# A change to a kernel

A Trainium2 kernel in raw Bass. Each change is traced through the code before it is run; then its result is given, and at the end why.

## The inputs

From the reference program:

~~~python
kernel_name = 'mk_flamingo_gated_d2_seqx_r4_f0cb65'
~~~

The reference program's inputs, by name, type and shape:

~~~text
x: float32 [16, 100, 256]
ctx_1024: float32 [16, 361, 256]
mask_Bx1xSxS2_bk1: bool [16, 1, 100, 361]
g_xattn: float32 [2]
g_ffn: float32 [2]
L0_xattn_Wq: float32 [256, 256]
L0_xattn_bq: float32 [256]
L0_xattn_Wk: float32 [256, 256]
L0_xattn_bk: float32 [256]
L0_xattn_Wv: float32 [256, 256]
L0_xattn_bv: float32 [256]
L0_xattn_Wo: float32 [256, 256]
L0_xattn_bo: float32 [256]
L0_ffn_W_gate_router: float32 [256, 8]
L0_ffn_expert_bias: float32 [8]
L0_ffn_Wg: float32 [8, 256, 192]
L0_ffn_Wu: float32 [8, 256, 192]
L0_ffn_Wd: float32 [8, 192, 256]
L0_ffn_Wg_s: float32 [256, 192]
L0_ffn_Wu_s: float32 [256, 192]
L0_ffn_Wd_s: float32 [192, 256]
L1_xattn_W_q: float32 [256, 256]
L1_xattn_W_k: float32 [256, 256]
L1_xattn_W_v: float32 [256, 256]
L1_xattn_W_o: float32 [256, 256]
L1_xattn_b_o: float32 [256]
L1_ffn_gate_W: float32 [8, 256]
L1_ffn_gate_b: float32 [8]
L1_ffn_wi_W: float32 [1024, 256]
L1_ffn_wi_b: float32 [1024]
L1_ffn_wo_W: float32 [256, 1024]
L1_ffn_wo_b: float32 [256]
L1_ffn_lora_A: float32 [8, 4, 256]
L1_ffn_lora_B: float32 [8, 1024, 4]
~~~

## The kernel

This version passes the check below. Parts that the changes do not touch are left out, as marked.

~~~python
import concourse.bass as bass
from concourse import mybir
from contextlib import ExitStack
F32 = mybir.dt.float32
F32R = mybir.dt.float32r
BF16 = mybir.dt.bfloat16
U8 = mybir.dt.uint8
U32 = mybir.dt.uint32
I32 = mybir.dt.int32
ALU = mybir.AluOpType
ACT = mybir.ActivationFunctionType
AX = mybir.AxisListType
B, S, S2, D, H = 16, 100, 361, 256, 16
HD = D // H
P = 128
KT = D // P
# ... lines 17 to 63 left out
def build(nc, io, out):
    ctx = ExitStack()
    with ctx:
# ... lines 67 to 70 left out
        def dram(name, shape, dt):
            return nc.dram_tensor(name, shape, dt, kind="Internal").ap()
        ps = ctx.enter_context(nc.psum_tensor("ps", [P, 8, 512], F32))
# ... lines 74 to 76 left out
        w_attn = [{n: sb(f"w{n}{l}", [P, KT, D]) for n in "qko"} for l in range(2)]
# ... lines 78 to 101 left out
        s_wa = [{n: sem(f"attn0_w{n}") for n in "kqvo"}, {n: s_wa1 for n in "kqvo"}]
# ... lines 103 to 108 left out
        Q0, F0, Q1, F1N = range(4)
# ... lines 110 to 118 left out
        AN = ("k_ready", "k1", "k_rest1", "k2", "k3", "v_ready", "v_copied", "bias", "biasT", "s_ready", "max",
# ... lines 120 to 126 left out
        IB = B // 2
# ... lines 128 to 143 left out
        STATS = {Q0: 0, F0: B, F1N: 2 * B}
# ... lines 145 to 206 left out
        for l in range(2):
            w_attn[l]["v"] = T[f"wv{l}"]
# ... lines 209 to 235 left out
        before = asb("before", [S, 2, E])
# ... lines 237 to 281 left out
        def loaded(l, n):
            if n % 2:
                return 16 * NLOAD * (l * IB + n // 2 + 1)
            return 16 * (NST * (l + 1) + NLOAD * (l * (IB - 1) + n // 2))
        def keys_stored(l, n):
            return 16 * NPIECE * (l * (IB - 1 + n % 2) + n // 2 + n % 2)
# ... lines 288 to 299 left out
        START = 1
# ... lines 301 to 307 left out
        def _(sp):
            def ctx_load(l, n, p, fresh):
# ... lines 310 to 313 left out
                sp.dma_start(cT[p][:, :, 0:S2], io["ctxT"][n]).then_inc(d["ctx"][p], 16)
            def mask_load(n, p, fresh):
# ... lines 316 to 318 left out
                sp.dma_start(masku[p][:, :], io["mask"][n]).then_inc(s_mask[p], 16)
                sp.dma_start(maskTu[p][:, :, :], io["maskT"][n]).then_inc(s_mask[p], 16)
            def k_store(l, n):
# ... lines 322 to 325 left out
                for j in range(NPIECE):
                    if j == 0:
                        sp.wait_ge(a["k1"], START + KT * (n + 1))
                    elif j == 1:
# ... lines 330 to 346 left out
            def queries_split(l, g, part):
# ... lines 348 to 350 left out
                elif part == 1:
# ... lines 352 to 354 left out
            def first_keys(l, part):
# ... lines 356 to 358 left out
                elif part == 1:
# ... lines 360 to 387 left out
            def x_load(g):
                sp.dma_start(x_sb[:, g * GB:(g + 1) * GB, :],
                             io["x"][g * GB:(g + 1) * GB].rearrange("b s d -> s b d")).then_inc(s_x[g], 16)
            def small_vectors():
                sp.dma_start(bvT[:, :], io["L0_xattn_bv"]).then_inc(s_const, 16)
                sp.dma_start(bo_b[0][:, :], io["L0_xattn_bo"].partition_broadcast(S)).then_inc(s_const, 16)
                sp.dma_start(bo_b[1][:, :], io["L1_xattn_b_o"].partition_broadcast(S)).then_inc(s_const, 16)
                sp.dma_start(gates[:, 0:2], io["g_xattn"].partition_broadcast(P)).then_inc(s_const, 16)
                sp.dma_start(gates[:, 2:4], io["g_ffn"].partition_broadcast(P)).then_inc(s_const, 16)
                sp.dma_start(iota8[:, :], io["iota8"].partition_broadcast(S)).then_inc(s_const, 16)
                sp.dma_start(ebias[:, :], io["L0_ffn_expert_bias"].partition_broadcast(S)).then_inc(s_const, 16)
                sp.dma_start(gb_b[:, :], io["L1_ffn_gate_b"].partition_broadcast(S)).then_inc(s_const, 16)
                sp.dma_start(wob[:, :], io["L1_ffn_wo_b"]).then_inc(s_const, 16)
                sp.dma_start(tri[:, :], io["tri"]).then_inc(s_const, 16)
                sp.dma_start(regions[:, :], io["regions"].partition_broadcast(S)).then_inc(s_const, 16)
                sp.dma_start(tabc[:, :], io["tabc"].partition_broadcast(S)).then_inc(s_const, 16)
                sp.dma_start(Wr[:, :, :], io["L0_ffn_W_gate_router"].rearrange("(k p) e -> p k e", p=P)).then_inc(s_const, 16)
            def expert_up(e, w):
                src = ("L0_ffn_Wg", "L0_ffn_Wu")[w]
                sp.dma_start(Wgu[:, bass.ds(1 + e, 1), :, w * F:(w + 1) * F],
                             io[src][e].rearrange("(k p) f -> p k f", p=P)).then_inc(s_wf[0], 16)
            def expert_down(e, c):
                sp.dma_start(Wd[:, bass.ds(1 + e, 1), c, :],
                             io["L0_ffn_Wd"][e].rearrange("(c p) d -> c p d", p=FH)[c]).then_inc(s_wf[0], 16)
            def shared_weights():
                for w, src in enumerate(("L0_ffn_Wg_s", "L0_ffn_Wu_s")):
                    sp.dma_start(Wgu[:, 0, :, w * F:(w + 1) * F], io[src].rearrange("(k p) f -> p k f", p=P)).then_inc(s_wf[0], 16)
                for c in range(2):
                    sp.dma_start(Wd[:, 0, c, :], io["L0_ffn_Wd_s"][c * FH:(c + 1) * FH]).then_inc(s_wf[0], 16)
            def later_weights():
                for n in "kqvo":
                    sp.dma_start(w_attn[1][n][:, :, :], io[f"L1_xattn_W_{n}"].rearrange("(k p) n -> p k n", p=P)).then_inc(s_wa[1][n], 16)
                sp.dma_start(WgA[:, :, 0:E1 * R1], io["loraAT"].rearrange("(k p) n -> p k n", p=P)).then_inc(s_wf[1], 16)
                sp.dma_start(WgA[:, :, E1 * R1:GA], io["gateT"].rearrange("(k p) n -> p k n", p=P)).then_inc(s_wf[1], 16)
                sp.dma_start(wib[:, :], io["L1_ffn_wi_b"]).then_inc(s_wf[1], 16)
# ... lines 423 to 426 left out
            def inner_weights(c):
                k, h = c // 2, slice(c % 2 * F1 // 2, (c % 2 + 1) * F1 // 2)
                sp.dma_start(wiT[:, k, h], io["wiT"][k * P:(k + 1) * P, h]).then_inc(s_wf[1], 16)
# ... lines 430 to 436 left out
            def outer_weights(c):
                t = 2 * c
                sp.dma_start(woT[:, t:t + 2, :], io["woT"].rearrange("(t p) n -> p t n", p=P)[:, t:t + 2, :]).then_inc(s_wf[1], 16)
            def step(l, b, u, i, has_ctx, has_k, weights=None):
                if has_ctx:
                    ctx_load(l, b + 3, 1 - u, False)
                if l == 1 and u == 0 and 2 <= b <= 12:
                    q_store(l, b // 2 + 1)
                if has_k:
                    k_load(l, b + 2, 0)
                    q_load(l, b + 2, 0)
                    if l == 0 and b == 0:
                        q_store(l, 3)
                    if l == 0 and weights is not None:
                        expert_up(weights, u)
                        expert_down(weights, u)
                    if l == 1 and 8 <= b < 12:
                        inner_weights(b - 8)
                    if l == 1 and b == 12:
                        outer_weights(0)
                        outer_weights(1)
                    max_load(l, b + 1, 1 - u)
                    sp.wait_ge(sd["mload"][1 - u], 16 * (i + u + 1))
                    sp.sem_inc(s_held, 1)
                    k_load(l, b + 2, 1)
                    q_load(l, b + 2, 1)
                    if l == 1 and b == 13:
                        outer_weights(2)
                        outer_weights(3)
                        for r in range(LPROD):
                            sp.dma_start(BT[r * LR:(r + 1) * LR, :], io["loraBT"]).then_inc(s_wf[1], 16)
                if l == 0 and has_ctx:
                    mask_load(b + 3, 1 - u, False)
                if has_ctx:
                    k_store(l, b + 3)
            def attn(l):
                if l == 0:
                    x_load(0)
                    ctx_load(l, 0, 0, True)
                    mask_load(0, 0, True)
                    x_load(1)
# ... lines 478 to 483 stand in the diff
                    restore_rows(l)
                first_keys(l, 0)
                if l == 0:
                    x_load(2)
                    mask_load(1, 1, True)
                first_keys(l, 1)
                first_keys(l, 2)
                first_queries(l, 0)
# ... lines 492 to 497 stand in the diff
                for half in range(2):
# ... lines 499 to 507 stand in the diff
                if l == 0:
                    mask_load(2, 0, False)
                    q_store(l, 2)
                else:
                    q_store(l, 1)
                for n in range(B - 4):
                    step(l, n, n % 2, n // 2 + l * IB, True, True, n // 2)
                for b in range(B - 4, B - 2):
                    step(l, b, b % 2, b // 2 + l * IB, b + 3 < B, True)
                    if l == 0 and b == B - 4:
                        for e in range(B // 2 - 2, E):
                            for w in range(2):
                                expert_up(e, w)
                                expert_down(e, w)
                        shared_weights()
                max_load(l, B - 1, 1)
            attn(0)
            def zero_fill():
                sp.wait_ge(s0["tab"], START + 3)
                for e in range(E):
                    r = nc.values_load(pad_row[0:1, e:e + 1], engines=(mybir.EngineType.SP,), min_val=0, max_val=E * REGION - ZROWS,
                                       skip_runtime_bounds_check_because=COUNTED_ROWS)
                    sp.dma_start(scr_x[bass.ds(r, ZROWS)].rearrange("(p j) d -> p j d", p=ZPART),
                                 bc(yt[0][0:ZPART, :].unsqueeze(1), [ZPART, ZROWS // ZPART, D])).then_inc(s_zero, 16)
            def rows_load(i):
                if i >= 3:
                    sp.wait_ge(s0["xT"], START + i - 2)
                r = nc.values_load(x_row[0:1, i:i + 1], engines=(mybir.EngineType.SP,), min_val=0, max_val=E * REGION - TM,
                                   skip_runtime_bounds_check_because=COUNTED_ROWS)
                sp.dma_start(xg[i % 3][:, :], scr_x[bass.ds(r, TM)]).then_inc(s_xg[i % 3], 16)
            def rows_store(i):
                sp.wait_ge(s0["y_copied"], START + i + 1)
                sp.dma_start(scr_y[i * TM:(i + 1) * TM], yt[i % 2][:, :]).then_inc(s_yst[i % 2], 16)
            sp.wait_ge(sa[0]["x"], START + B)
            ctx_load(1, 0, 0, True)
            ctx_load(1, 1, 1, True)
# ... lines 544 to 562 left out
        def _(pool):
# ... lines 564 to 571 left out
            def norm(p, g):
                t = slice(g * GB, (g + 1) * GB)
                pool.wait_ge(sn["mv"], START + B * p + GB * (g + 1))
                nc.gpsimd.tensor_scalar(var_eps[:, t], mean_var[:, t, 1], EPS, None, ALU.add).then_inc(sn["veps"], 1)
                pool.wait_ge(sn["veps"], START + NORMS[p] + g + 1)
                nc.gpsimd.tensor_tensor(rstd[:, t], var_eps[:, t], neg_half[:, t], ALU.pow).then_inc(sn["rstd"], 1)
# ... lines 578 to 598 left out
                a = sa[l]
                pool.wait_ge(a["k2"], START + n + 1)
                nc.gpsimd.tensor_tensor(kp[:, 2, :, :], kr[:, :, :], kp[:, 1, :, :], ALU.subtract).then_inc(a["k3"], 1)
            def add_bias(l, g):
                pool.wait_ge(s_bo, 5)
                pool.wait_ge(sn["xn"], START + B * 2 * l + GB * (g + 1))
                t = slice(g * GB, (g + 1) * GB)
                nc.gpsimd.tensor_tensor(x_sb[:, t, :], x_sb[:, t, :], bc(gbo[l][:, :].unsqueeze(1), [S, GB, D]),
                                        ALU.add).then_inc(s_xb, 1)
            def add_bias_pair(j):
                pool.wait_ge(sn["xn"], START + B * Q1 + 2 * j + 2)
                t = slice(2 * j, 2 * j + 2)
                nc.gpsimd.tensor_tensor(x_sb[:, t, :], x_sb[:, t, :], bc(gbo[1][:, :].unsqueeze(1), [S, 2, D]),
                                        ALU.add).then_inc(s_xb, 1)
            def split_pair(j):
                u = j % 2
                q = sq[u]
                pool.wait_ge(q["q2"], START + JQ + j // 2 + 1)
                nc.gpsimd.tensor_tensor(qp[u][:, 2, :, 0:2 * S], qr[u][:, :, 0:2 * S], qp[u][:, 1, :, 0:2 * S],
                                        ALU.subtract).then_inc(q["q3"], 1)
            def gather(b):
                p = b % SLOTS
                if b >= SLOTS:
                    pool.wait_ge(s_comb, 2 * (b - SLOTS + 1))
                for j in range(2):
                    nc.gpsimd.indirect_dma_start(yg[:, p, j, :], None, scr_y,
                                                 bass.IndirectOffsetOnAxis(yposi[:, j, b:b + 1], 0)).then_inc(s_gat[p], 16)
            def attn(l):
                def split_q(g):
                    u = g % 2
                    q = sq[u]
                    pool.wait_ge(q["q2"], START + l * JQ + g // 2 + 1)
                    nc.gpsimd.tensor_tensor(qp[u][:, 2, :, :], qr[u][:, :, :], qp[u][:, 1, :, :], ALU.subtract).then_inc(q["q3"], 1)
                if l == 0:
                    norm(Q0, 0)
                    k3(l, 0)
# ... lines 635 to 643 stand in the diff
                    k3(l, 2)
                    split_q(2)
                    biasT_(1, 1, True)
                    split_q(3)
                else:
                    pool.wait_ge(s0["rt"], START + routed(NPAIR) + NROWS)
                    for p in range(2):
                        pool.wait_ge(s_yst[p], 16 * NT // 2)
                    for b in range(SLOTS):
                        gather(b)
                    for p in range(2):
                        nc.gpsimd.memset(V1[p][:, :, :, HD:HD + 1], 1.0).then_inc(s_vones, 1)
                    norm_pair(Q1, 0)
                    gather(3)
                    k3(l, 0)
                    split_pair(0)
                    gather(4)
                    norm_pair(Q1, 1)
                    k3(l, 1)
                    gather(5)
                    k3(l, 2)
                    split_pair(1)
                    norm_pair(Q1, 2)
                    gather(6)
                    gather(7)
                    for j in range(2):
                        add_bias_pair(j)
                    for n in range(B - 3):
                        if n + 8 < B:
                            gather(n + 8)
                        if n % 2 == 1 and n <= 11:
                            add_bias_pair((n + 3) // 2)
                            split_pair((n + 3) // 2)
                        k3(l, n + 3)
                        if n % 2 == 1 and n <= 9:
                            norm_pair(Q1, (n + 5) // 2)
# ... lines 680 to 695 left out
                if l == 1:
                    for g in range(GE):
                        norm(F1N, g)
# ... lines 699 to 722 left out
            norm(F1N, GE)
        @block.scalar
        def _(act):
            w0 = [w_attn[0][n] for n in "kqv"]
            act.dma_start(w0[0][:, :, :], io["L0_xattn_Wk"].rearrange("(k p) n -> p k n", p=P)).then_inc(s_wa[0]["k"], 16)
            act.dma_start(w0[1][:, :, :], io["L0_xattn_Wq"].rearrange("(k p) n -> p k n", p=P)).then_inc(s_wa[0]["q"], 16)
            act.dma_start(ident[:, :], io["ident"]).then_inc(s_ident, 16)
            act.dma_start(bk[0][:, :], io["L0_xattn_bk"]).then_inc(s_ident, 16)
            act.dma_start(bq4[0][:, :], io["L0_xattn_bq"]).then_inc(s_ident, 16)
            act.dma_start(w0[2][:, :, :], io["L0_xattn_Wv"].rearrange("(k p) n -> p k n", p=P)).then_inc(s_wa[0]["v"], 16)
# ... lines 733 to 735 left out
            def norm(p, g):
                act.wait_ge(sn["xnT"], START + GB + B * p + GB * (g + 1))
                bank = NBANKS[p][g]
                nc.scalar.activation(xT[:, :, g * GT:(g + 1) * GT], ps[:, bank:bank + KT, 0:GT], ACT.Copy).then_inc(sn["xT"], 1)
# ... lines 740 to 764 left out
            def scale_q(l):
                act.wait_ge(s_wa[l]["q"], WATTN[l])
                nc.scalar.activation(w_attn[l]["q"][:, :, :], w_attn[l]["q"][:, :, :], ACT.Copy, scale=SCALE).then_inc(s_wq[l], 1)
# ... lines 768 to 791 left out
            def split_first(l):
                act.wait_ge(s_wa[l]["v"], WATTN[l])
                nc.scalar.activation(wvh[:, :, :], w_attn[l]["v"][:, :, :], ACT.Copy).then_inc(sc_hi, 1)
                ctx_high(l, 0, 0, l * IB)
            def k_first(l, n, m):
                a, d = sa[l], sd
                if m == 0 and n == 1:
                    for half in range(KT):
                        act.wait_ge(d["kload"][half][0], loaded(l, 0))
                elif m == 0 and n > 1:
                    act.wait_ge(d["kst"][(n - 1) % 2], keys_stored(l, n - 1))
                elif m == 0 and l == 1:
                    act.wait_ge(d["kst"][(B - 1) % 2], keys_stored(0, B - 1))
                act.wait_ge(a["k_ready"], START + KT * n + m + 1)
                nc.scalar.activation(kp[:, 0, m, :], ps[:, 4 + m, 0:S2], ACT.Identity, bias=bk[l][:, m:m + 1]).then_inc(a["k1"], 1)
            def first_keys(l, part):
# ... lines 808 to 810 left out
                elif part == 1:
# ... lines 812 to 817 left out
            def k_second(l, n):
                a = sa[l]
                act.wait_ge(a["k_rest1"], START + KT * (n + 1))
                nc.scalar.activation(kp[:, 1, :, :], kr[:, :, :], ACT.Copy).then_inc(a["k2"], 1)
# ... lines 822 to 853 left out
            def step(l, b, u, i, has_o, has_k, has_2, has_b):
# ... lines 855 to 872 left out
                if not has_b:
# ... lines 874 to 876 left out
                    else:
                        high(s1, *EARLY[1][:2])
                        norm(F1N, 0)
# ... lines 880 to 882 left out
                if not has_b and l == 1:
                    norm(F1N, 1)
                if has_k:
                    k_first(l, b + 3, 0)
                exps(l, b, 3, (0,))
                if has_b:
                    copy_max(l, b + 1, (u, i + 1), 7)
                exps(l, b, 3, (1, 2))
                if has_k:
                    k_first(l, b + 3, 1)
                if has_k:
                    k_second(l, b + 3)
                if l == 0 and not has_b:
                    high_piece(3)
                copy_o(l, b)
            def attn(l):
                if l == 1:
                    act.wait_ge(s0["lg"], START + 2)
                    act.wait_ge(s_scat, 16 * 2 * B)
                if l == 0:
                    scale_q(l)
                for m in range(KT):
                    k_first(l, 0, m)
                if l == 0:
                    norm(Q0, 0)
                else:
                    norm_pair(Q1, 0)
                k_second(l, 0)
                if l == 0:
                    q_first(l, 0)
                    q_second(l, 0)
                    act.wait_ge(s_setup, NSETUP)
                    split_first(0)
                    norm(Q0, 1)
                    for part in range(NPIECE):
                        first_keys(l, part)
                else:
                    first_keys(l, 0)
                    first_keys(l, 1)
                    pair_first(0, 7)
                    act.wait_ge(s_vones, NKEPT + 2)
                    pair_second(0)
# ... lines 925 to 940 stand in the diff
                    norm(Q0, 2)
                k_first(l, 2, 0)
                if l == 1:
                    norm_pair(Q1, 1)
                k_first(l, 2, 1)
                if l == 0:
                    norm(Q0, GE)
                k_second(l, 2)
                if l == 0:
                    q_first(l, 2)
                    act.wait_ge(s_const, NCONST)
                    nc.scalar.activation(gates[:, :], gates[:, :], ACT.Tanh).then_inc(s_gates, 1)
                else:
                    pair_first(1, 7)
                copy_max(l, 0, (1, IB) if l else None, 0)
                act.wait_ge(s_gates, 2)
                nc.scalar.activation(ahead[:, :], gates[:, 0:1], ACT.Exp)
                if l == 0:
                    q_second(l, 2)
                    q_first(l, 3)
                    q_second(l, 3)
                else:
                    pair_second(1)
                step(l, 0, 0, l * IB, False, True, True, True)
                step(l, 1, 1, l * IB, True, True, True, True)
                for n in range(2, B - 4):
                    step(l, n, n % 2, n // 2 + l * IB, True, True, True, True)
                for b in range(B - 4, B):
                    if b == B - 1:
                        if l == 0:
                            act.wait_ge(s_wf[0], 16 * NWF0)
                            high_piece(0)
                            high_piece(1)
                        else:
                            act.wait_ge(s_wf[1], 16 * NWF1)
                            high(s1, *EARLY[0][:2])
                    step(l, b, b % 2, b // 2 + l * IB, True, b + 3 < B, b + 2 < B, b + 1 < B)
# ... lines 978 to 980 left out
                else:
                    norm(F1N, 2)
# ... lines 983 to 1023 left out
            def items(a, b):
# ... lines 1025 to 1027 left out
                for n in range(a - 1, b + 1):
# ... lines 1029 to 1047 left out
                    if n == NI - 7:
                        split_first(1)
                        ctx_high(1, 1, 1, IB)
# ... lines 1051 to 1062 left out
            def group1(g, first, last):
                for i in range(NFT1):
# ... lines 1065 to 1069 left out
                    if first and i == 4:
                        norm(F1N, GE)
# ... lines 1072 to 1086 left out
        def _(dve):
# ... lines 1088 to 1101 left out
            def norm(p, g):
                dve.wait_ge(sn["rstd"], START + NORMS[p] + g + 1)
                if p > 0:
                    dve.wait_ge(sa[p // 2]["x"], START + GB * (g + 1))
                for t in range(GB):
                    b = g * GB + t
                    dve.wait_ge(sn["xnT"], START + B * p + b + 1)
                    nc.vector.tensor_scalar(xn[:, t, :], x_sb[:, b, :], mean_var[:, b, 0:1], rstd[:, b:b + 1],
                                            ALU.subtract, ALU.mult).then_inc(sn["xn"], 1)
            def norm_pair(p, j, rows=(0, 1)):
# ... lines 1112 to 1119 left out
                for t in rows:
# ... lines 1121 to 1123 left out
                    elif b >= B - GB:
# ... lines 1125 to 1134 left out
            def q_rest(l, g):
                u, j = g % 2, g // 2
                q = sq[u]
                dve.wait_ge(q["q3"], START + l * JQ + j)
                for m in range(KT):
                    dve.wait_ge(q["q1"], START + KT * (l * JQ + j) + m + 1)
                    nc.vector.scalar_tensor_tensor(qr[u][:, m, :], ps[:, QBANK[g] + m, 0:GT], bq4[l][:, m:m + 1], qp[u][:, 0, m, :],
                                                   ALU.add, ALU.subtract).then_inc(q["rest1"], 1)
# ... lines 1143 to 1158 left out
            def route_part(j, k):
# ... lines 1160 to 1166 left out
                elif k == 1:
# ... lines 1168 to 1170 left out
                elif k == 2:
                    dve.wait_ge(r, START + base)
                    nc.vector.tensor_tensor(bsc[:, bs, :], sc[:, bs, :], bc(ebias[:, :].unsqueeze(1), sh), ALU.add).then_inc(r, 1)
                elif k == 3:
# ... lines 1175 to 1178 left out
                elif k == 4:
# ... lines 1180 to 1183 left out
                elif k == 5:
                    dve.wait_ge(r, START + base + 3)
                    nc.vector.tensor_copy(ixf[:, bs, :], ix8[:, bs, 0:2]).then_inc(r, 1)
                elif k < 8:
# ... lines 1188 to 1190 left out
                elif k == 8:
                    dve.wait_ge(r, START + base + 6)
                    nc.vector.tensor_tensor(wsel[:, bs, :], oh[:, 0, bs, :], oh[:, 1, bs, :], ALU.add).then_inc(r, 1)
                elif k == 9:
# ... lines 1195 to 1199 left out
                elif k == 10:
# ... lines 1201 to 1210 left out
            def position_part(j, k):
# ... lines 1212 to 1217 left out
                elif k == 1:
# ... lines 1219 to 1315 left out
            def wv_low(l):
                dve.wait_ge(sc_hi, v_parts(l, -1))
                nc.vector.tensor_tensor(wvl[l][:, :, :], w_attn[l]["v"][:, :, :], wvh[:, :, :].bitcast(F32),
# ... lines 1319 to 1325 left out
            def k_rest(l, n, m):
# ... lines 1327 to 1330 left out
                nc.vector.scalar_tensor_tensor(kr[:, m, :], ps[:, 4 + m, 0:S2], bk[l][:, m:m + 1], kp[:, 0, m, :],
                                               ALU.add, ALU.subtract).then_inc(a["k_rest1"], 1)
# ... lines 1333 to 1380 left out
            def between(l, b, u, h):
# ... lines 1382 to 1386 left out
                if l == 0 and u == 1 and b >= 5:
                    if h < 5:
                        route_part((b - 5) // 2, h)
                    elif 7 <= h < 13:
# ... lines 1391 to 1393 left out
                if l == 0 and u == 0 and b >= 6:
                    if h == 5:
                        place_pair((b - 6) // 2)
                    elif 6 <= h < 9:
# ... lines 1398 to 1425 left out
            def step(l, b, u, i, has_o, has_k, has_2, has_b):
                if l == 0 and not has_b:
                    last_step0(b)
                    return
                for h in range(H):
                    if has_b:
                        maxima(l, b + 1, 1 - u, h, h + 1, SBANKS)
                    between(l, b, u, h)
                    if has_o and h == 2:
                        divide(l, b - 1)
                    if has_o and h == 8:
                        add_attention(l, b - 1)
                if has_b:
                    split_max(l, b + 1)
                if has_k:
                    k_rest(l, b + 3, 0)
                if has_2:
                    ctx_low(l, b + 2, u)
                if has_k:
                    k_rest(l, b + 3, 1)
                if has_o:
                    stats(2 * l + 1, b - 1, sa[l]["x"], b)
                if l == 0 and u == 0 and b >= 2:
                    stats_end(F0, b - 2, b)
                if l == 1 and b + 6 < B:
                    combine(b + 6)
                    if u == 1:
                        pair_stats((b + 5) // 2)
            def attn(l):
                if l == 0:
                    stats_x(0)
                    norm(Q0, 0)
                    k_rest(l, 0, 0)
                    stats_x(1)
                    k_rest(l, 0, 1)
                    q_rest(l, 0)
# ... lines 1462 to 1472 stand in the diff
                        k_rest(l, 0, m)
                    ctx_low(1, 0, 0)
                    pair_rest(0, 7)
                    combine(2)
                    combine(3)
                    pair_stats(1)
                    for m in range(KT):
                        k_rest(l, 1, m)
                ctx_low(l, 1, 1)
                if l == 0:
                    stats_x(3)
                maxima(l, 0, 0, 0, 4, SBANKS0)
                if l == 0:
                    norm(Q0, GE)
                maxima(l, 0, 0, 4, 6, SBANKS0)
                k_rest(l, 2, 0)
                if l == 1:
                    norm_pair(Q1, 1)
                maxima(l, 0, 0, 6, 9, SBANKS0)
                k_rest(l, 2, 1)
                maxima(l, 0, 0, 9, H, SBANKS0)
                split_max(l, 0)
                if l == 1:
                    pair_rest(1, 7)
                if l == 1:
                    combine(4)
                    combine(5)
                    pair_stats(2)
                else:
                    q_rest(l, 2)
                    dve.wait_ge(s_const, NCONST)
                    nc.vector.tensor_copy(onT[:, :, :], bc(bvT[:, :].unsqueeze(2), [P, KT, S])).then_inc(s_bo, 1)
                    q_rest(l, 3)
                    dve.wait_ge(s_gates, 2)
                    fold_biases()
                step(l, 0, 0, l * IB, False, True, True, True)
                if l == 0:
                    dve.wait_ge(s_xb, NG)
                step(l, 1, 1, l * IB, True, True, True, True)
                for n in range(2, B - 4):
                    step(l, n, n % 2, n // 2 + l * IB, True, True, True, True)
                for b in range(B - 4, B):
                    if l == 1 and b == B - 1:
                        norm(F1N, 0)
                    step(l, b, b % 2, b // 2 + l * IB, True, b + 3 < B, b + 2 < B, b + 1 < B)
                    if l == 1 and b == B - 3:
                        stats_end(F1N, 0, GE * GB)
                if l == 1:
                    norm(F1N, 1)
                    norm(F1N, 2)
# ... lines 1523 to 1551 left out
            def stats_x(g):
# ... lines 1553 to 1555 left out
                stats_end(Q0, g * GB, (g + 1) * GB)
# ... lines 1557 to 1657 left out
            def group1(g, first, last):
                for i in range(NFT1):
# ... lines 1660 to 1662 left out
                    if first and i == 1:
                        norm(F1N, GE)
# ... lines 1665 to 1677 left out
        def _(pe):
# ... lines 1679 to 1683 left out
            def norm(p, g):
                banks = NBANKS[p]
                before = [j for j in range(g) if banks[j] == banks[g]]
                if before:
                    pe.wait_ge(sn["xT"], START + NORMS[p] + before[-1] + 1)
                for t in range(GB):
                    pe.wait_ge(sn["xn"], START + B * p + GB * g + t + 1)
                    rows = xn[:, t, :]
                    for k in range(KT):
                        x = nc.tensor.transpose(ps[:, banks[g] + k, t * S:(t + 1) * S],
                                                rows[:, k * P:(k + 1) * P], ident[0:S, 0:S])
                    x.then_inc(sn["xnT"], 1)
# ... lines 1696 to 1724 left out
            def project_pair(j, bank):
# ... lines 1726 to 1729 left out
                for m in range(KT):
                    for k in range(KT):
                        x = mm(ps[:, bank, m * 2 * S:(m + 1) * 2 * S], w_attn[1]["q"][:, k, m * P:(m + 1) * P],
                               xT[:, k, 2 * j * S:2 * (j + 1) * S], start=k == 0, stop=k == KT - 1)
                x.then_inc(q["ready"], 1)
            def project_q(l, g, m):
                q = sq[g % 2]
                if m == 0:
                    pe.wait_ge(sn["xT"], START + (NG if g == 2 else g + 1))
                    if g == 3:
                        pe.wait_ge(sq[0]["rest1"], START + KT * JQ * (l + 1))
                for k in range(KT):
                    x = mm(ps[:, QBANK[g] + m, 0:GT], w_attn[l]["q"][:, k, m * P:(m + 1) * P],
                           xT[:, k, g * GT:(g + 1) * GT], start=k == 0, stop=k == KT - 1)
                x.then_inc(q["ready"], 1)
            def logits(l, g):
                s, w, n = s1, WgA, GA
                if g == 0:
                    pe.wait_ge(s_wf[1], 16 * NWF1)
                pe.wait_ge(sn["xT"], START + NORMS[2 * l + 1] + g + 1)
                if g == 2:
                    pe.wait_ge(s["lg_copied"], START + g - 1)
                elif g < 2:
                    pe.wait_ge(sa[l]["v_copied"], START + 2 * B)
                for k in range(KT):
                    x = mm(ps[0:n, LBANK[g], 0:GT], w[:, k, :], xT[:, k, g * GT:(g + 1) * GT], start=k == 0, stop=k == KT - 1)
                x.then_inc(s["lgT"], 1)
            def turn_logits(l, part):
                s, n = s1, GA
                g0, g1 = PARTS[part]
                pe.wait_ge(s["lg_copied"], START + g1)
                for b in range(g0 * GB, g1 * GB):
                    c = (b - g0 * GB) * n
                    x = nc.tensor.transpose(ps[0:S, 6 + part, c:c + n], lgT[0:n, b * S:(b + 1) * S], ident[0:n, 0:n])
                x.then_inc(s["lg"], 1)
            def project_k(l, n, p, idx, m, ks=range(KT)):
                a, d = sa[l], sd
                if m == 0 and 0 in ks:
                    pe.wait_ge(d["ctx"][p], 16 * (idx + 1))
                if 0 not in ks:
                    pass
                elif n > 1:
# ... lines 1772 to 1781 stand in the diff
                if KT - 1 in ks:
                    x.then_inc(a["k_ready"], 1)
            def project_v(l, n, p, t, k, last_k):
                a = sa[l]
                if t != 1 and k == 0:
                    if last_k is None:
                        pe.wait_ge(a["v_copied"], START + 2 * (n - 1) + t // 2 + 1)
                    else:
                        pe.wait_ge(a["k_rest1"], START + KT * last_k + t // 2 + 1)
                if t == 0 and k == 0:
                    pe.wait_ge(sc_lo, v_parts(l, n))
                rows = slice(t * P, (t + 1) * P)
                x = split_mm(ps[:, 4 + t // 2, (t % 2) * D:(t % 2 + 1) * D], (cTh[p][:, k, rows], cTl[p][:, k, rows]),
                             (wvh[:, k, :], wvl[l][:, k, :]), k == 0, k == KT - 1)
                if t > 0 and k == KT - 1:
                    x.then_inc(a["v_ready"], 1)
            def score(l, n, p, h, banks):
                a = sa[l]
                if not isinstance(n, int) or H * n + h >= len(banks):
                    pe.wait_ge(a["max"], START + H * n + h + 1 - len(banks))
                mm(ps[0:S, banks[h % len(banks)], 0:S2], QS[p][0:SROWS, h, :], KS[p][0:SROWS, h * S2:(h + 1) * S2],
                   start=True, stop=True).then_inc(a["s_ready"], 1)
            def turn_max(l, n, done, bank):
                a = sa[l]
                pe.wait_ge(a["msplit"], START + MROWS * (n + 1))
                if done is not None:
                    pe.wait_ge(a["mp"], START + n)
                    pe.wait_ge(a["x"], START + done)
                nc.tensor.transpose(ps[0:MROWS * H, bank, 0:S], mxs[:, :], ident[0:S, 0:S]).then_inc(a["mT"], 1)
            def score_T(l, b, p, hg, t):
                a = sa[l]
                c = hg * NKT + t
                pe.wait_ge(a["exp"], START + NKT * NHG * b + c + 1)
                dst = ps[:, c % 2, 0:HQ * S]
                if l == 0:
# ... lines 1817 to 1846 left out
            def project_o(l, b):
                a = sa[l]
                pe.wait_ge(a["onT_copied"], START + b + 1)
                for k in range(KT):
                    x = mm(ps[0:S, 7, D:2 * D], onT[:, k, :], w_attn[l]["o"][:, k, :], start=k == 0, stop=k == KT - 1)
                x.then_inc(a["wo"], 1)
            def step(l, b, u, i, has_o, has_k, has_2, has_b):
# ... lines 1854 to 1859 left out
                def values(t):
                    if has_2:
                        for k in range(KT):
                            project_v(l, b + 2, u, t, k, b + 3 if has_k else None)
                def last_values():
                    if has_o and has_b:
                        for k in range(KT):
                            project_v(l, b + 1, 1 - u, NKT - 1, k, b + 2 if has_2 else None)
# ... lines 1868 to 1897 left out
                if not has_b and l == 1:
                    norm(F1N, 0)
# ... lines 1900 to 1904 left out
                if l == 1 and b <= 11:
                    if u == 0 and b <= 10:
                        pe.wait_ge(sn["xT"], START + NORMS[Q1] + (b + 4) // 2 + 1)
                    elif u == 1:
                        j = (b + 3) // 2
                        pe.wait_ge(sq[j % 2]["rest1"], START + KT * JQ + j // 2 + 1)
                if l == 0 and not has_b:
                    count_pair(NPAIR - 3)
                weigh(l, b, u, 0)
                if l == 0 and not has_b:
                    logits_pair(NPAIR - 2)
                next_score(9)
                for t in range(NKT):
                    score_T(l, b, u, 2, t)
                    next_score(10 + t)
                if not has_b and l == 1:
                    norm(F1N, 1)
                    logits(l, 0)
                for k in range(KT):
                    if has_k:
                        project_k(l, b + 3, 1 - u, i + 1 + u, 0, (k,))
                    next_score(13 + k)
                score_T(l, b, u, 3, 0)
                next_score(15)
                if has_k:
                    project_k(l, b + 3, 1 - u, i + 1 + u, 1)
                score_T(l, b, u, 3, 1)
                if has_b:
                    turn_max(l, b + 1, b, 7)
                score_T(l, b, u, 3, 2)
                if not has_b and l == 1:
                    norm(F1N, 2)
                    logits(l, 1)
                for hg in range(1, NHG):
                    weigh(l, b, u, hg)
                for t in range(NKT - 1):
                    values(t)
            def attn(l):
                pe.wait_ge(s_wa[l]["k"], WATTN[l])
                def keys(n, p, idx):
                    for m in range(KT):
                        project_k(l, n, p, idx, m)
# ... lines 1947 to 1953 stand in the diff
                if l == 0:
                    keys(0, 0, l * IB)
                    pe.wait_ge(s_setup, NSETUP)
                    pe.wait_ge(s_ident, 48)
# ... lines 1958 to 1967 stand in the diff
                        project_k(l, 0, 0, l * IB, m)
                    norm_pair(Q1, 0)
                    pe.wait_ge(s_wq[l], 1)
                    project_pair(0, 7)
                    values(0, 0, range(NKT))
                    keys(1, 1, l * IB)
                pe.sem_inc(sa[l]["exp"], 2)
                pe.sem_inc(sa[l]["pv"], NHG)
                if l == 0:
                    for u in range(2):
                        pe.wait_ge(sq[u]["rest1"], START + KT)
                for h in range(H):
                    if h % HH == 0:
                        pe.wait_ge(sd["kload"][h // HH][0], loaded(l, 0))
                        pe.wait_ge(s_fq[h // HH], 16 * NST * (l + 1))
                    score(l, 0, 0, h, SBANKS0)
                    if h in K2_AT:
                        project_k(l, 2, 0, 1 + l * IB, K2_AT.index(h))
                    if l == 0 and h == N2_AT:
                        norm(Q0, 2)
                    if l == 0 and h == N3_AT:
                        norm(Q0, GE)
                    if l == 1 and h == N3_AT:
                        norm_pair(Q1, 1)
                    if l == 1 and h == Q2_AT[1]:
                        project_pair(1, 7)
                    if l == 0 and h in Q2_AT:
                        project_q(l, 2, Q2_AT.index(h))
                values(1, 1, range(2))
                turn_max(l, 0, None, 0)
                values(1, 1, range(2, NKT))
                if l == 0:
                    queries(3)
                for u in range(2):
                    pe.wait_ge(sq[u]["rest1"], START + KT * JQ + l)
                pe.wait_ge(s_wa[l]["o"], WATTN[l])
                if l == 0:
                    pe.wait_ge(s_bo, 1)
                    for k in range(KT):
                        x = mm(ps[0:S, 7, D:2 * D], onT[:, k, :], w_attn[0]["o"][:, k, :], start=k == 0, stop=k == KT - 1)
# ... lines 2008 to 2014 left out
                step(l, 0, 0, l * IB, False, True, True, True)
                step(l, 1, 1, l * IB, True, True, True, True)
                for n in range(2, B - 4):
                    step(l, n, n % 2, n // 2 + l * IB, True, True, True, True)
                for b in range(B - 4, B):
                    step(l, b, b % 2, b // 2 + l * IB, True, b + 3 < B, b + 2 < B, b + 1 < B)
# ... lines 2021 to 2082 left out
            def down(n, e):
# ... lines 2084 to 2086 left out
                elif n > 1:
# ... lines 2088 to 2160 left out
            def group1(g, first, last):
# ... lines 2162 to 2168 left out
                for i in range(2 if first else 0, NFT1):
# ... lines 2170 to 2174 left out
                    if first and i == 4:
                        norm(F1N, GE)
# ... lines 2177 to 2197 left out
_DIRECT = ["x", "g_xattn", "g_ffn", "L0_xattn_Wv", "L0_xattn_Wo", "L0_xattn_bo",
# ... lines 2199 to 2201 left out
def kernel(**inputs):
# ... lines 2203 to 2233 left out
    arrays, io = {}, {}
    for n, v in lay.items():
        v = np.ascontiguousarray(v)
        arrays[f"in_{n}"] = v
        io[n] = nc.dram_tensor(f"in_{n}", v.shape, mybir.dt.from_np(v.dtype), kind="ExternalInput").ap()
    out = nc.dram_tensor("out", (B, S, D), F32, kind="ExternalOutput").ap()
    build(nc, io, out)
    r = run_bass_kernel_spmd(nc, [arrays], core_ids=[0])
    return r.results[0]["out"]
~~~

## The check

Each version is built for the chip and then run in the instruction-level simulator with its race detector on. The run must end, and the outputs must be finite and agree with the reference within bounds. A version can fail by a data race, a semaphore race, a deadlock, NaN or inf, wrong values, a read of memory that it has not written, or a refusal by the build. The simulator fills memory that was never written with NaN and refuses most reads of bytes that still belong to an earlier tile.

## Change 1, to the kernel above

~~~diff
--- before.py
+++ after.py
@@ -478,6 +478,7 @@
                     ctx_load(l, 1, 1, True)
                     sp.wait_ge(s_vones, 1)
                     sp.dma_start(scr_ones.rearrange("(p n) -> p n", p=P), ident_bf[:, :]).then_inc(s_rows, 16)
+                    small_vectors()
                     sp.wait_ge(s_started, 3)
                 else:
                     sp.wait_ge(s0["y"], START + NSH + NT)
@@ -492,6 +493,8 @@
                 if l == 0:
                     x_load(3)
                 first_queries(l, 1)
+                if l == 0:
+                    sp.dma_start(w_attn[0]["o"][:, :, :], io["L0_xattn_Wo"].rearrange("(k p) n -> p k n", p=P)).then_inc(s_wa[0]["o"], 16)
                 q_store(l, 0)
                 ctx_load(l, 2, 0, False)
                 k_store(l, 1)
@@ -499,9 +502,7 @@
                     k_load(l, 1, half)
                     q_load(l, 1, half)
                 if l == 0:
-                    sp.dma_start(w_attn[0]["o"][:, :, :], io["L0_xattn_Wo"].rearrange("(k p) n -> p k n", p=P)).then_inc(s_wa[0]["o"], 16)
                     restore_rows(l)
-                    small_vectors()
                     q_store(l, 1)
                 k_store(l, 2)
                 max_load(l, 0, 0)
@@ -635,9 +636,9 @@
                     norm(Q0, 1)
                     split_q(0)
                     bias(0, 0, 0, True)
+                    split_q(1)
                     norm(Q0, 2)
                     k3(l, 1)
-                    split_q(1)
                     norm(Q0, 3)
                     biasT_(0, 0, True)
                     bias(1, 1, 0, True)
@@ -925,16 +926,16 @@
                     first_keys(l, 2)
                     for part in range(2):
                         v_copy(l, 0, 0, part)
-                for m in range(KT):
-                    k_first(l, 1, m)
                 if l == 0:
                     q_first(l, 1)
-                k_second(l, 1)
-                if l == 0:
                     q_second(l, 1)
                     act.wait_ge(s_vones, NKEPT)
                     for part in range(2):
                         v_copy(l, 0, 0, part)
+                for m in range(KT):
+                    k_first(l, 1, m)
+                k_second(l, 1)
+                if l == 0:
                     ctx_high(0, 1, 1, 0)
                     act.wait_ge(s_rows, 16)
                     nc.scalar.activation(ident_bf[:, :], ident[:, :], ACT.Copy).then_inc(s_gates, 1)
@@ -1462,11 +1463,11 @@
                     norm(Q0, 1)
                     wv_low(0)
                     ctx_low(0, 0, 0)
+                    q_rest(l, 1)
                     stats_x(2)
+                    norm(Q0, 2)
                     for m in range(KT):
                         k_rest(l, 1, m)
-                    q_rest(l, 1)
-                    norm(Q0, 2)
                 else:
                     norm_pair(Q1, 0)
                     for m in range(KT):
@@ -1772,10 +1773,8 @@
                     pe.wait_ge(a["v_copied"], START + 2 * (n - 2) + m + 1)
                     if l == 1 and n == 2:
                         pe.wait_ge(a["k_rest1"], START + KT + m + 1)
-                elif n == 1 and l == 1:
+                elif n == 1:
                     pe.wait_ge(a["v_copied"], START + m + 1)
-                elif n == 1:
-                    pe.wait_ge(a["k_rest1"], START + m + 1)
                 for k in ks:
                     x = mm(ps[:, 4 + m, 0:S2], w_attn[l]["k"][:, k, m * P:(m + 1) * P], cT[p][:, k, 0:S2],
                            start=k == 0, stop=k == KT - 1)
@@ -1947,7 +1946,7 @@
                 def values(n, p, tiles):
                     for t in tiles:
                         for k in range(KT):
-                            project_v(l, n, p, t, k, 0 if l == 1 and n == 0 else n + 1)
+                            project_v(l, n, p, t, k, 0 if n == 0 else n + 1)
                 def queries(g):
                     for m in range(KT):
                         project_q(l, g, m)
@@ -1958,10 +1957,10 @@
                     norm(Q0, 0)
                     pe.wait_ge(s_wq[l], 2)
                     queries(0)
-                    keys(1, 1, l * IB)
                     norm(Q0, 1)
                     queries(1)
                     values(0, 0, range(NKT))
+                    keys(1, 1, l * IB)
                 else:
                     for m in range(KT):
                         pe.wait_ge(s0["x"], START + B - 1 + m)
~~~

### Trace

1. Hunks in order.
 - SP: `small_vectors()` (13 DMAs, `s_const`) moves ahead of `s_started`; the `w_attn[0]["o"]` load moves before `q_store(l, 0)`.
 - Pool: `split_q(1)` moves before `norm(Q0, 2)`.
 - Act, layer 0: `q_first/q_second(1)` and `v_copy(0)` precede `k_first/k_second(1)`.
 - DVE, layer 0: `q_rest(1)` and `norm(Q0, 2)` precede `k_rest(1)`.
 - PE `project_k`: n == 1 now waits `v_copied` in both layers.
 - PE `values`: `last_k` is 0 for n == 0 in both layers.
 - PE layer 0: `keys(1)` follows `values(0)`. Banks 4 and 5 are reused in a new order.

2. SP. Do early constant loads break a wait? The printed users are `act.wait_ge(s_const, NCONST)` and `dve.wait_ge(s_const, NCONST)`. The same 13 increments arrive, so the total is unchanged. The Wo load still gives one increment of 16 to `s_wa[0]["o"]`. PE waits `WATTN[l]` before using it. Where the small vectors' buffers are allocated is left out; no printed line has an earlier owner write them or `w_attn[0]["o"]` in layer 0.

3. Could the Pool order cause a deadlock? `split_q(1)` needs q2 from Act `q_second(1)`, which follows `q_first(1)` and needs DVE `q_rest(1)`. DVE reaches that after `ctx_low(0,0,0)`, before `stats_x(2)` and `norm(Q0, 2)`. PE `queries(1)` needs only xT group 1, from Act `norm(Q0, 1)`, already earlier. Only then does Pool compute rstd for group 2, which DVE awaits afterwards. No cycle.

4. Act. `v_copy(0)` now precedes `k_first(1)`. It needs `v_ready`, from `values(0)` on PE, which no longer sits behind `keys(1)`. Its `sc_lo` wait is fed by `wv_low(0)` and `ctx_low(0,0,0)`, both before the moved DVE lines. `s_vones` at NKEPT comes from left-out code; SP awaits its first increment early. No cycle appears in the printed lines.

5. Banks 4/5, first trip. `project_k(0)` writes keys 0. `values(0)`: t=0 waits `k_rest1 >= START+1`, t=2 waits `START+2`. DVE `k_rest(0,0,m)` supplies both, so v0 overwrites only after keys 0 are read. Closed by `START + KT * last_k + t // 2 + 1` with last_k = 0.

6. Second trip: `keys(1)` overwrites v0. m=0 waits `v_copied >= START+1`, m=1 waits `START+2`. Act copies parts 0 and 1 of v0 before its `k_first(1)`. This closes too.

7. Third trip: `project_k(0, 2, ...)` overwrites keys 1 in `ps[:, 4 + m, 0:S2]`. Its wait is `v_copied >= START + 2*(2-2) + m + 1`, that is START+1 and START+2: the very values `keys(1)` already met. The wait that would cover keys 1 is `if l == 1 and n == 2: pe.wait_ge(a["k_rest1"], START + KT + m + 1)`, and it is skipped for l = 0. Formerly v0 came after keys 1 and its copy implied that keys 1 had been read. That implication is gone.

8. Does another PE wait order it? `sq[u]["rest1"] >= START + KT` covers `q_rest(1)`, but DVE now runs that before `k_rest(1)`. `kload` and `s_fq` concern item 0. The `ctx` wait is for the cT[0] load; SP issues it before `k_store(1)`, and its inner waits are left out. `norm(Q0, 2)` needs DVE `norm(Q0, 2)`, also now before `k_rest(1)`.

9. `score` remains: for h >= len(SBANKS0) it waits `max >= START + h + 1 - len`. DVE maxima follow `k_rest(1)`, so this would cover a `K2_AT[0]` at or above len(SBANKS0). Both constants are left out. DVE does `k_rest(2, 0)` after maximum 5, so the position may be early or late. Layer 1 has the same order of maxima after `k_rest(1)`, yet carries the explicit `k_rest1` wait, which suggests that scores alone do not cover it.

10. Last trips of the start: `values(1,1)` has last_k = 2 and waits `k_rest1` START+5 and START+6, so v1 over keys 2 is closed. From n=3 on, `v_copied >= START + 2*(n-2)+m+1` refers to v of n-2, issued after keys n-1, so it holds.

11. Weighing. Every order except step 7's closes on printed lines. There PE writes banks 4/5 while Act `k_first(1)` or DVE `k_rest(1)` may still read them. The PSUM page of the Trainium skill calls for guarding by bank and quadrant across engines; wrong values would be secondary to the detector's report. The doubt is whether `K2_AT` lies behind a `max` wait. The forecast is a data race on keys 1, in layer 0.

Verdict before the run: it fails with a data race (chance of passing: 25 in 100).

### Result

The version failed with a data race.

~~~text
PsumBankConflict: PSUM bank conflict (core 0): PE WRITE(ps) and the earlier Activation READ(ps) both use PSUM bank 4, partitions 0-31, and nothing orders them: the earlier instruction is Activation instruction #30 and engine PE is only synchronized with Activation instructions through #29.
Prior Instruction I-2705 : ACT Activation wait:S[a0_k_ready]>=4 out=[dt.bfloat16@kp_set:[[2166, 128], [1, 361]]] in=[dt.float32@ps_set+2048:[[4096, 128], [1, 361]], dt.float32@bk_0_set:[[2, 128], [1, 1]], 1, 0] func=ActivationFunctionType.Identity  update:S[a0_k1]++1
Current Instruction I-8852 :  PE Matmult wait:S[a0_v_copied]>=2 out=[dt.float32@ps_set+2048:[[4096, 128], [1, 361]]] in=[dt.float32@cT0_set:[[768, 128], [1, 361]], dt.float32@wk0_set:[[512, 128], [1, 128]]] start_tensor_calc=True stop_tensor_calc=False tile_size=(128, 128) tile_position=(0, 0) 
~~~

## Trying a fix

Step 7. The PE write to bank 4 after `a0_v_copied>=2` is `project_k(0, 2, ...)` with m = 0. Activation #30 is `k_first(0, 1, 0)`, updating `a0_k1`. Layer 0 needs the `k_rest1` wait at START + KT + m + 1, at least for bank 4.

~~~diff
--- before.py
+++ after.py
@@ -1772,5 +1772,5 @@
                 elif n > 1:
                     pe.wait_ge(a["v_copied"], START + 2 * (n - 2) + m + 1)
-                    if l == 1 and n == 2:
+                    if n == 2:
                         pe.wait_ge(a["k_rest1"], START + KT + m + 1)
                 elif n == 1:
~~~

DVE `k_rest(0, 1, m)` reads both the bank and Act's `kp`, so its increment likely covers both readers. It precedes all maxima, and `keys(1)` precedes the scores, so the wait adds no visible cycle: DVE `norm(Q0, 2)` needs only earlier transposes. The main risk is a fault hidden behind the first, perhaps in buffers that the early constant loads touch or in left-out bank tables. Chance of passing: 85 in 100.

The patched version passed the check.

The run confirms the cause and that the added wait blocks nothing in the simulator; the patched version was not run on a chip. The patch cures the fault and keeps every hunk of the change. It holds keys 2, and what PE issues after them, until keys 1 have been read, and the one line serves both banks. That `k_rest` itself waits for Act's `k1`, so that its increment covers both readers, rests on left-out lines; the pass bears it out. The forecast's "`norm(Q0, 2)` needs only earlier transposes" is wrong: DVE also waits `sn["rstd"]`, fed by Pool. That the transposes are earlier ones rests on left-out lines.

## Why change 1 failed

The next writer of a PSUM bank has to be ordered, directly or through other waits, after the readers of the tenant it overwrites. Before the change that order was indirect: `values(0, 0, ...)` came after keys 1 with `last_k` = 1, so v0 waited `k_rest1` >= START + KT + t // 2 + 1, and its copy implied that keys 1 had been read. The PSUM page of the Trainium skill requires ordering by bank and quadrant. A chip could raise a collision, misread, or overwrite keys 1 too early.

The trace in hindsight. Step 7 decided it and holds, on the bank order that steps 5 and 6 give. Step 9's open doubt, whether a `max` wait before `K2_AT[0]` covers keys 1, is settled by the first message: PE was synchronized with Act only through the instruction before the read. Step 4 leaned on left-out lines for `s_vones`, and step 9 on left-out constants and on analogy with the guard of layer 1. Step 11 claimed too much in saying that every other order closes on printed lines, since steps 2 and 4 name left-out code that they depend on.

To carry over. When two producers that share a PSUM bank swap order, recompute for the next writer which tenant its wait value covers. A count already met by the tenant just before it orders nothing against that tenant's readers.
